# A change to a kernel

A Trainium2 kernel in raw Bass. Each change is traced through the code before it is run; then its result is given, and at the end why.

## The inputs

From the reference program:

~~~python
kernel_name = 'mk_vit_tower_postln_d4_tok_img1024_r4_c03c64'
~~~

The reference program's inputs, by name, type and shape:

~~~text
x: float32 [32, 3, 128, 128]
L0_tok_W: float32 [256, 768]
L0_tok_b: float32 [256]
L0_attn_qkv_w: float32 [768, 256]
L0_attn_q_norm_w: float32 [16]
L0_attn_q_norm_b: float32 [16]
L0_attn_k_norm_w: float32 [16]
L0_attn_k_norm_b: float32 [16]
L0_attn_proj_w: float32 [256, 256]
L0_attn_proj_b: float32 [256]
L0_ffn_norm_scale: float32 [256]
L0_ffn_w_router: float32 [8, 256]
L0_ffn_w_up: float32 [8, 1408, 256]
L0_ffn_w_down: float32 [8, 256, 704]
L1_attn_Wq: float32 [256, 256]
L1_attn_Wk: float32 [256, 256]
L1_attn_Wv: float32 [256, 256]
L1_attn_Wo: float32 [256, 256]
L1_attn_Wbet: float32 [256, 16]
L1_attn_Wf: float32 [256, 16]
L1_attn_norm_w: float32 [256]
L1_ffn_W_r: float32 [256, 256]
L1_ffn_W_k: float32 [256, 256]
L1_ffn_W_v: float32 [256, 256]
L1_ffn_mu_r: float32 [256]
L1_ffn_mu_k: float32 [256]
L2_attn_w_qkv: float32 [768, 256]
L2_attn_w_out: float32 [256, 256]
L2_ffn_controller: float32 [256, 16, 4]
L2_ffn_f1: float32 [256, 16, 4, 64]
L2_ffn_f2: float32 [16, 4, 64, 256]
L2_ffn_bias: float32 [16, 4, 64]
L3_attn_W: float32 [256, 256]
L3_attn_b: float32 [256]
L3_ffn_weight_int8: int8 [256, 256]
L3_ffn_weight_scale: float32 [256, 1]
L3_ffn_bias: float32 [256]
~~~

## The kernel

This version passes the check below. Parts that the changes do not touch are left out, as marked.

~~~python
from contextlib import ExitStack
import concourse.bass as bass
from concourse import mybir
ALU = mybir.AluOpType
ACT = mybir.ActivationFunctionType
AX = mybir.AxisListType
F32 = mybir.dt.float32
BF16 = mybir.dt.bfloat16
I32 = mybir.dt.int32
U32 = mybir.dt.uint32
I8 = mybir.dt.int8
P = 128
# ... lines 13 to 26 left out
E = 8
HID = 704
HIDC = -(-HID // P)
HLAST = HID - (HIDC - 1) * P
SLOTS = 40
USED = 2 * T + E - 1
# ... lines 33 to 38 left out
class Tally:
    def __init__(self, eng, sem, turn=0, per=0):
        self.eng, self.sem, self.base, self.n = eng, sem, turn * per, 0
    def mark(self, ins):
        ins.then_inc(self.sem, 1)
        self.n += 1
# ... lines 45 to 48 left out
def bcast(ap, axis, n):
    ap = ap.unsqueeze(axis)
    shape = [int(s) for s in ap.shape]
    shape[axis] = n
    return ap.to_broadcast(shape)
# ... lines 54 to 66 left out
def keep_warm(pe, out, ident, times):
    for _ in range(times):
        pe.matmul(out, ident, ident, start=True, stop=True, skip_group_check=True)
def transposes(pe, out, src, ident, chunks):
    for c in range(chunks):
        ins = pe.transpose(out[:, c, :], src[:, c * P:(c + 1) * P], ident)
# ... lines 73 to 119 left out
def attention_act(act, sem, turn, p, s, B, stage, scale):
# ... lines 121 to 129 left out
    if stage in ("exp_a", "exp_b"):
# ... lines 131 to 133 left out
        for k in range(2):
            r = 2 * half + k
            ins = act.activation(pt[:, r, :, :], B[r].rearrange("p (c n) -> p c n", c=HC), ACT.Exp, scale=scale)
# ... lines 137 to 143 left out
def attention_dve(dve, sem, turn, p, s, B, tally, stage):
# ... lines 145 to 154 left out
    if stage == "divide":
        dve.wait_ge(sem("o_made"), v)
        o = heads(B[1])
        tally.mark(dve.reciprocal(s["den"], o[:, :, HD]))
        tally.settle()
        dve.tensor_tensor(s["o"].rearrange("p (h x) -> p h x", h=HEADS), o[:, :, 0:HD], bcast(s["den"], 2, HD),
# ... lines 161 to 179 left out
        ins = pe.transpose(out[:, c * P:(c + 1) * P], probs[:, c * P:(c + 1) * P], ident)
# ... lines 181 to 205 left out
def vit_tower(nc, io, out):
    ctx = ExitStack()
    with ctx:
        def sb(name, shape, dt=F32, where=ctx):
            return where.enter_context(nc.sbuf_tensor(name, shape, dt))
        banks = ctx.enter_context(nc.psum_tensor("banks", [P, 8, 512], F32))
        H = sb("H", [P, T, D])
        ident = sb("ident", [P, P])
# ... lines 214 to 216 left out
        const_in = ctx.enter_context(nc.semaphore("routing_in"))
        xn_rows = nc.dram_tensor("xn_rows", (T * P, D), F32).ap()
        token_rows = nc.dram_tensor("token_rows", ((2 * T + USED) * P, D), F32).ap()
# ... lines 220 to 224 left out
        const = routing_constants(nc, ctx)
# ... lines 226 to 228 left out
        def fetch_constants(sp):
            for name in const:
                sp.dma_start(const[name][:], io[name]).then_inc(const_in, 16)
        embed_and_first_attention(nc, io, banks, H, ident, minus_half, loaded, scores_all, top, which, xn_rows, fetch_constants,
                                  first_constants)
        vit_rest(nc, io, banks, H, ident, ident_bf, minus_half, const, const_in, scores_all, top, which, gate, xn_rows,
# ... lines 235 to 238 left out
def embed_and_first_attention(nc, io, banks, H, ident, minus_half, loaded, scores_all, top, which, xn_rows, fetch_constants, first_constants):
    with ExitStack() as ctx:
        def sb(name, shape, dt=F32):
            return ctx.enter_context(nc.sbuf_tensor(name, shape, dt))
        sem = Sems(nc, ctx, "a")
# ... lines 244 to 307 left out
        with nc.Block() as block:
# ... lines 309 to 353 left out
            def _(pe):
# ... lines 355 to 445 left out
                def warm(bank, times):
                    def step(t):
                        keep_warm(pe, banks[:, bank, 0:P], ident[:, :], times.get(t, 0))
# ... lines 449 to 456 left out
            def _(act):
# ... lines 458 to 470 left out
                def exponent(t):
                    act.wait_ge(sem("shifted"), t + 1)
                    act.activation(probs[:, :], probs[:, :], ACT.Exp, scale=HD ** -0.5).then_inc(sem("probs"), 1)
                def head_guess(t):
# ... lines 475 to 477 left out
                    act.activation(log_var[:, :], hs[:, :], ACT.Ln, bias=head_eps[:, :], scale=1.0 / HD
                                   ).then_inc(sem("head_log"), 1)
                    act.wait_ge(sem("head_log"), t + 1)
                    act.activation(guess[:, :], log_var[:, :], ACT.Exp, scale=-0.5).then_inc(sem("head_guess"), 1)
# ... lines 482 to 498 left out
                def copy_qk(t):
                    act.wait_ge(sem("qkT_made"), t + 1)
                    act.activation(QT[:, :, :], halves(QKT[:, 0:D]), ACT.Identity, bias=head_w[:, 1:2],
                                   scale=head_w[:, 0:1]).then_inc(sem("qT_copied"), 1)
                    for e in range(2):
                        ins = act.activation(KT[:, :, :, e, :].rearrange("p c i k -> p (c i) k"),
                                             QKT[:, D:2 * D].rearrange("p (c k) -> p c k", k=TOK), ACT.Identity,
                                             bias=k_cols[:, 1, e:e + 1], scale=k_cols[:, 0, e:e + 1])
                    ins.then_inc(sem("kT_copied"), 1)
                def rms(t):
# ... lines 509 to 511 left out
                    act.activation(sq2[:, :], H[:, t, :], ACT.Square, accum_out=ss[:, :]).then_inc(sem("rms_sum"), 1)
# ... lines 513 to 518 left out
            def _(dve):
# ... lines 520 to 532 left out
                def shift(t):
# ... lines 534 to 539 left out
                    dve.tensor_tensor(by_head_key(probs[:, :]), scores_view(S), bcast(by_head(neg[:, :]), 3, TOK),
# ... lines 541 to 551 left out
                def normed(t):
                    dve.wait_ge(sem("ln_rstd"), t + 1)
                    dve.tensor_scalar(H[:, t, :], r[:, :], agg[:, 0:1], agg[:, 1:2], ALU.subtract, ALU.mult
                                      ).then_inc(sem("ln_done"), 1)
                def scale_heads(t):
                    dve.wait_ge(sem("head_guess"), t + 1)
                    dve.tensor_tensor(newton[:, :], guess[:, :], guess[:, :], ALU.mult).then_inc(sem("newton_a"), 1)
                    dve.wait_ge(sem("newton_a"), t + 1)
                    dve.wait_ge(sem("head_var"), t + 1)
                    dve.scalar_tensor_tensor(out=newton[:, :], in0=newton[:, :], scalar=-0.5, in1=head_var[:, :],
                                             op0=ALU.mult, op1=ALU.mult).then_inc(sem("newton_b"), 1)
                    dve.wait_ge(sem("newton_b"), t + 1)
                    dve.scalar_tensor_tensor(out=rstd[:, :], in0=newton[:, :], scalar=1.5, in1=guess[:, :],
                                             op0=ALU.add, op1=ALU.mult).then_inc(sem("head_rstd"), 1)
                    dve.wait_ge(sem("head_rstd"), t + 1)
                    if t:
                        dve.wait_ge(sem("qkT_made"), t)
                    dve.tensor_tensor(per_head(qk[:, :]), per_head(QK), bcast(rstd[:, :], 2, HD), ALU.mult
                                      ).then_inc(sem("qk_scaled"), 1)
                def copy_PT(t):
                    dve.wait_ge(sem("PT_made"), t + 1)
                    dve.tensor_copy(PT[:, 4:8, :].rearrange("p c n -> p (c n)"), PTB[:, 4 * P:8 * P]
                                    ).then_inc(sem("PT_high"), 1)
                def rms(t):
                    dve.wait_ge(sem("rms_sum"), t + 1)
                    dve.tensor_scalar(ss[:, :], ss[:, :], 1.0 / D, 1e-6, ALU.mult, ALU.add).then_inc(sem("rms_ready"), 1)
                def divide(t):
                    dve.wait_ge(sem("o_made"), t + 1)
                    dve.reciprocal(den[:, :], out_view(O)[:, :, HD]).then_inc(sem("den"), 1)
                    dve.wait_ge(sem("den"), t + 1)
                    if t:
                        dve.wait_ge(sem("oT_made"), t)
                    dve.tensor_tensor(per_head(o[:, :]), out_view(O)[:, :, 0:HD], bcast(den[:, :], 2, HD), ALU.mult
                                      ).then_inc(sem("o_divided"), 1)
                def scaled(t):
                    dve.wait_ge(sem("rms_rstd"), t + 1)
                    dve.scalar_tensor_tensor(out=xn_all[:, t, :], in0=H[:, t, :], scalar=ss[:, :], in1=rms_w[:, :],
                                             op0=ALU.mult, op1=ALU.mult).then_inc(sem("xn_made"), 1)
                def keep_scores(lo, hi):
                    dve.wait_ge(sem("routed"), hi)
                    dve.tensor_copy(scores_all[:, lo:hi, :].rearrange("p t e -> p (t e)"), ROUTED[:, lo * E:hi * E]
                                    ).then_inc(sem("scores_kept"), 1)
                    dve.wait_ge(sem("scores_kept"), 1 if hi < T else 2)
                    for t in range(lo, hi):
                        ins = dve.max(top[:, t, :], scores_all[:, t, :])
                    ins.then_inc(sem("tops"), 1)
                    dve.wait_ge(sem("tops"), 1 if hi < T else 2)
                    for t in range(lo, hi):
                        ins = dve.max_index(which[:, t, :], top[:, t, :], scores_all[:, t, :])
                    ins.then_inc(sem("choices"), 1)
                def first_scores(t):
                    if t == T - 1:
                        keep_scores(0, T - 2)
                dve.memset(minus_half[:, :], -0.5).then_inc(sem("half_set"), 1)
                dve.memset(head_eps[:, :], 1e-5).then_inc(sem("eps_set"), 1)
                for b in VB:
                    dve.memset(b[:], 0.0).then_inc(sem("VB_zero"), 1)
                dve.wait_ge(sem("VB_zero"), 2)
                for i, b in enumerate(VB):
                    for e in range(2):
                        ins = dve.memset(b[e * TOK:(e + 1) * TOK, :, :, e, HD], 1.0)
                ins.then_inc(sem("VB_cleared"), 1)
                dve.wait_ge(sem("second_weights"), 16 * len(second))
                heads = w_qkv[:, :, 0:2 * D].rearrange("p c (h x) -> p c h x", x=HD)
                dve.tensor_reduce(w_mean[:, :, :], heads, AX.X, ALU.add).then_inc(sem("w_sums"), 1)
                dve.wait_ge(sem("w_sums"), 1)
                dve.tensor_scalar(w_mean[:, :, :], w_mean[:, :, :], 1.0 / HD, None, ALU.mult).then_inc(sem("w_means"), 1)
                dve.wait_ge(sem("w_means"), 1)
                for c in range(DC):
                    ins = dve.tensor_tensor(heads[:, c, :, :], heads[:, c, :, :], bcast(w_mean[:, c, :], 2, HD),
                                            ALU.subtract)
                ins.then_inc(sem("weights_centred"), 1)
                dve.tensor_scalar(k_cols[:, 0, :], parity[:, :], head_w[:, 2:3], None, ALU.mult)
                dve.wait_ge(sem("k_bias_made"), 1)
                dve.tensor_scalar(k_cols[:, 1, :], parity[:, :], QKT[:, 0:1], None, ALU.mult).then_inc(sem("k_cols"), 1)
                dve.wait_ge(sem("first_weights"), 16 * len(first))
                dve.wait_ge(sem("third_weights"), 16 * len(third))
                ticks([(0, embedded), (2, add), (1, shift), (0, head_sums), (2, normed), (0, scale_heads), (1, copy_PT),
                       (2, rms), (1, divide), (1, first_scores), (2, scaled)])
                keep_scores(T - 2, T)
DEEP = 3
ROWS = 4
# ... lines 634 to 639 stand in the diff
    def sb(name, shape, dt=F32):
        return ctx.enter_context(nc.sbuf_tensor(name, shape, dt))
    return {"ramp": sb("ramp", [P, E]), "before": sb("before", [P, P], BF16), "ones": sb("ones", [P, P], BF16),
            "keep": sb("keep", [P, E * T]), "keep_e": sb("keep_e", [P, E]), "full": sb("full", [P, T]),
            "tile_no": sb("tile_no", [P, SLOTS]), "row_no": sb("row_no", [P, P]),
            "slot_start": sb("slot_start", [P, USED]), "pair_start": sb("pair_start", [P, PAIRS]),
            "lane": sb("lane", [P, 1]), "dump": sb("dump", [P, USED])}
def expert_layer(nc, ctx, sem, io, banks, ident, const, const_in, scores_all, top, which, gate, xn_rows, token_rows,
                 early_loads):
    def sb(name, shape, dt=F32):
        return ctx.enter_context(nc.sbuf_tensor(name, shape, dt))
    w_up = [sb(f"w_up{p}", [P, DC, 2 * HID]) for p in range(DEEP)]
    w_down = [sb(f"w_down{p}", [P, HIDC, D]) for p in range(DEEP)]
    rows = [sb(f"rows{p}", [P, D]) for p in range(ROWS)]
    rowsT = [sb(f"rowsT{p}", [P, DC, P]) for p in range(2)]
    silu = [sb(f"silu{p}", [P, HIDC, P]) for p in range(2)]
    hT = [sb(f"hT{p}", [P, HIDC, P]) for p in range(2)]
    res = [sb(f"res{p}", [P, D]) for p in range(KEPT)]
    which_f = sb("which_f", [P, T, 2])
    hot = sb("hot", [P, 2, T, E])
    both = sb("both", [P, T, E], BF16)
    shifted = sb("shifted", [P, T, E])
    total = sb("total", [P, T])
    tiles_before = sb("tiles_before", [P, E, T])
    per_tile = sb("per_tile", [P, E, T])
    cmp = sb("cmp", [P, E, T])
    need, ends, first = (sb(n, [P, E]) for n in ("need", "ends", "first"))
    where = sb("where", [P, T, E])
    picked = sb("picked", [P, 2, T, E])
    slot = sb("slot", [P, PAIRS])
    slot_at = sb("slot_at", [P, PAIRS])
    row = sb("row", [P, PAIRS])
    past = sb("past", [P, SLOTS, E])
    tile_f = sb("tile_f", [P, SLOTS])
    tile_at = sb("tile_at", [P, SLOTS], I32)
    row_hot = sb("row_hot", [P, PAIRS, P], BF16)
# ... lines 676 to 681 stand in the diff
    NAMES = banks[:, 6, 0:USED]
    UP = [banks[:, 3 * p:3 * p + 3, :].rearrange("p b n -> p (b n)")[:, 0:2 * HID] for p in range(2)]
    Y = banks[:, 6, 0:D]
    XT = banks[:, 7, 0:D]
    FULL = HIDC - 1
    def sync(sp):
        sp.wait_ge(sem("tile_at"), 1)
        for j in range(USED):
            p = j % DEEP
            e = sp.value_load(tile_at[0:1, j:j + 1], min_val=0, max_val=E - 1)
            if j == 1:
                sp.wait_ge(sem("rows0"), 16)
            if j >= DEEP:
                sp.wait_ge(sem("up_made"), j - DEEP + 1)
            sp.dma_start(w_up[p][:, :, :], io["up_w"][:, bass.ds(e, 1), :, :].rearrange("p e c n -> p (e c) n")
                         ).then_inc(sem(f"up_in{p}"), 16)
            if j == 8:
                early_loads(sp)
    def gpsimd(pool):
        def fetch_down(j):
            p = j % DEEP
            e = pool.value_load(tile_at[0:1, j:j + 1], min_val=0, max_val=E - 1)
            if j >= DEEP:
                pool.wait_ge(sem("y_made"), j - DEEP + 1)
            pool.dma_start(w_down[p][:, :, :],
                           io["down_w"][:, bass.ds(e, 1), :, :].rearrange("p e c n -> p (e c) n")
                           ).then_inc(sem(f"down_in{p}"), 16)
        def gather(j):
            if j >= ROWS:
                pool.wait_ge(sem("rowsT_made"), j - ROWS + 1)
            pool.indirect_dma_start(
                out=rows[j % ROWS][:, :], out_offset=None, in_=xn_rows,
                in_offset=bass.IndirectOffsetOnAxis(ap=source[:, j:j + 1].bitcast(U32), axis=0)
            ).then_inc(sem(f"rows{j % ROWS}"), 16)
        def send(j):
            pool.wait_ge(sem("y_copied"), j + 1)
            pool.indirect_dma_start(
                out=token_rows, out_offset=bass.IndirectOffsetOnAxis(ap=target[:, j:j + 1].bitcast(U32), axis=0),
# ... lines 720 to 725 stand in the diff
        gather(0)
        gather(1)
        fetch_down(1)
        gather(2)
# ... lines 730 to 739 stand in the diff
    def all_sent(eng):
        for p in range(KEPT):
            eng.wait_ge(sem(f"sent{p}"), 16 * len(range(p, USED, KEPT)))
    def tensor(pe):
        def turn_rows(j):
            pe.wait_ge(sem(f"rows{j % ROWS}"), 16 * (j // ROWS) + 16)
            if j:
                pe.wait_ge(sem("rowsT_copied"), j)
            transposes(pe, XT.rearrange("p (c n) -> p c n", c=DC), rows[j % ROWS], ident[:, :], DC
                       ).then_inc(sem("rowsT_made"), 1)
        def up(j):
            w, x, out = w_up[j % DEEP], rowsT[j % 2], UP[j % 2]
            pe.wait_ge(sem(f"up_in{j % DEEP}"), 16 * (j // DEEP) + 16)
            pe.wait_ge(sem("rowsT_copied"), j + 1)
            if j >= 2:
                pe.wait_ge(sem("h_made"), j - 1)
            for m in range(2 * FULL + 1):
                for c in range(DC):
                    ins = pe.matmul(out[:, m * P:(m + 1) * P], w[:, c, m * P:(m + 1) * P], x[:, c, :],
                                    start=(c == 0), stop=(c == 1))
                if m == 3:
                    ins.then_inc(sem("gate_made"), 1)
                if m == 7:
                    ins.then_inc(sem("tail_made"), 1)
            ins.then_inc(sem("up_made"), 1)
        def down(j):
            pe.wait_ge(sem(f"down_in{j % DEEP}"), 16 * (j // DEEP) + 16)
            pe.wait_ge(sem("h_made"), j + 1)
            if j:
                pe.wait_ge(sem("y_copied"), j)
            for c in range(HIDC):
                ins = pe.matmul(Y, hT[j % 2][:, c, :], w_down[j % DEEP][:, c, :], start=(c == 0), stop=(c == FULL))
            ins.then_inc(sem("y_made"), 1)
        pe.wait_ge(const_in, 16 * len(const))
        pe.wait_ge(sem("both_hot"), 1)
        m = both[:, :, :].rearrange("p t e -> p (t e)")
        pe.matmul(rank_bank, const["before"][:, :], m, start=True, stop=True)
        pe.matmul(total_bank, const["ones"][:, :], m, start=True, stop=True).then_inc(sem("ranks"), 1)
# ... lines 778 to 789 stand in the diff
        pe.wait_ge(sem("h_padded"), 2)
        for j in range(USED):
            if j + 2 < USED:
                turn_rows(j + 2)
            if j + 1 < USED:
                up(j + 1)
            down(j)
    def scalar(act):
        def copy_rows(j):
            act.wait_ge(sem("rowsT_made"), j + 1)
            if j >= 2:
                act.wait_ge(sem("up_made"), j - 1)
            act.copy(rowsT[j % 2][:, :, :].rearrange("p c n -> p (c n)"), XT).then_inc(sem("rowsT_copied"), 1)
        def gate_values(j):
            out, s = UP[j % 2], silu[j % 2]
            act.wait_ge(sem("gate_made"), j + 1)
            if j >= 2:
                act.wait_ge(sem("h_made"), j - 1)
            act.activation(s[:, 0:4, :].rearrange("p c n -> p (c n)"), out[:, 0:4 * P], ACT.Silu)
            act.wait_ge(sem("tail_made"), j + 1)
            act.activation(s[:, 4, :], out[:, 4 * P:5 * P], ACT.Silu)
            act.activation(s[0:HLAST, 5, :], out[HLAST:P, 5 * P:6 * P], ACT.Silu).then_inc(sem("silu"), 1)
        act.wait_ge(sem("scores_shifted"), 1)
        act.activation(shifted[:, :, :], shifted[:, :, :], ACT.Exp).then_inc(sem("scores_exp"), 1)
# ... lines 814 to 822 stand in the diff
        gate_values(0)
        for j in range(USED):
            if j + 2 < USED:
                copy_rows(j + 2)
            if j + 1 < USED:
                gate_values(j + 1)
    def choose_slots(dve, tally):
        tally.mark(dve.tensor_copy(which_f[:, :, :], which[:, :, 0:2]))
        tally.settle()
        dve.wait_ge(const_in, 16 * len(const))
        for k in range(2):
            tally.mark(dve.tensor_tensor(hot[:, k, :, :], bcast(const["ramp"][:, :], 1, T), bcast(which_f[:, :, k], 2, E),
                                         ALU.is_equal))
        tally.settle()
        dve.tensor_tensor(both[:, :, :], hot[:, 0, :, :], hot[:, 1, :, :], ALU.add).then_inc(sem("both_hot"), 1)
        dve.tensor_tensor(shifted[:, :, :], scores_all[:, :, :], bcast(top[:, :, 0], 2, E), ALU.subtract
                          ).then_inc(sem("scores_shifted"), 1)
        dve.tensor_tensor(gate[:, 1, :], top[:, :, 1], top[:, :, 0], ALU.subtract).then_inc(sem("tops_shifted"), 1)
        dve.wait_ge(sem("ranks"), 1)
        tally.mark(dve.tensor_copy(per_tile[:, :, :], total_bank.rearrange("p (t e) -> p e t", e=E)))
        tally.settle()
        tally.mark(dve.tensor_tensor_scan(tiles_before[:, :, :].rearrange("p e t -> p (e t)"), const["keep"][:, :],
                                          per_tile[:, :, :].rearrange("p e t -> p (e t)"), 0.0, ALU.mult, ALU.add))
        tally.settle()
        tally.mark(dve.tensor_tensor(cmp[:, :, :], bcast(tiles_before[:, :, T - 1], 2, T),
                                     bcast(const["full"][:, :], 1, E), ALU.is_gt))
        tally.settle()
        tally.mark(dve.tensor_reduce(need[:, :], cmp[:, :, :], AX.X, ALU.add))
        tally.mark(dve.tensor_tensor(tiles_before[:, :, :], tiles_before[:, :, :], per_tile[:, :, :], ALU.subtract))
        tally.settle()
        tally.mark(dve.tensor_tensor_scan(ends[:, :], const["keep_e"][:, :], need[:, :], 0.0, ALU.mult, ALU.add))
        tally.settle()
        tally.mark(dve.tensor_tensor(first[:, :], ends[:, :], need[:, :], ALU.subtract))
        tally.mark(dve.tensor_tensor(where[:, :, :], rank_bank.rearrange("p (t e) -> p t e", e=E),
                                     tiles_before[:, :, :].rearrange("p e t -> p t e"), ALU.add))
        tally.settle()
        tally.mark(dve.tensor_scalar(first[:, :], first[:, :], float(P), -MIDDLE, ALU.mult, ALU.add))
        tally.settle()
        tally.mark(dve.tensor_tensor(where[:, :, :], where[:, :, :], bcast(first[:, :], 1, T), ALU.add))
        tally.settle()
        for k in range(2):
            tally.mark(dve.tensor_tensor(picked[:, k, :, :], hot[:, k, :, :], where[:, :, :], ALU.mult))
        tally.settle()
        tally.mark(dve.tensor_reduce(slot[:, :].rearrange("p (k t) -> p k t", k=2), picked[:, :, :, :], AX.X, ALU.add))
        tally.settle()
    def choose_experts(dve, tally):
        tally.mark(dve.tensor_tensor(past[:, :, :], bcast(const["tile_no"][:, :], 2, E), bcast(ends[:, :], 1, SLOTS),
                                     ALU.is_ge))
        tally.settle()
# ... lines 872 to 889 stand in the diff
        dve.wait_ge(sem("names"), 1)
        tally.mark(dve.tensor_scalar(source[:, :], NAMES, float(T * P - 1), None, ALU.add))
        tally.settle()
        dve.tensor_scalar(source[:, :], source[:, :], T * P - 1, None, ALU.bitwise_and).then_inc(sem("source"), 1)
        tally.mark(dve.tensor_scalar(empty[:, :], NAMES, 0.0, None, ALU.is_equal))
        tally.settle()
        tally.mark(dve.tensor_tensor(empty[:, :], empty[:, :], const["dump"][:, :], ALU.mult))
        tally.settle()
        dve.scalar_tensor_tensor(out=target[:, :], in0=NAMES, scalar=-1.0, in1=empty[:, :], op0=ALU.add, op1=ALU.add
                                 ).then_inc(sem("target"), 1)
    def weigh_choices(dve, tally):
        dve.wait_ge(sem("scores_exp"), 1)
        dve.wait_ge(sem("tops_exp"), 1)
        tally.mark(dve.tensor_reduce(total[:, :], shifted[:, :, :], AX.X, ALU.add))
        tally.settle()
        tally.mark(dve.tensor_scalar(total[:, :], total[:, :], 2.0, None, ALU.mult))
        tally.settle()
        tally.mark(dve.reciprocal(gate[:, 0, :], total[:, :]))
        tally.settle()
        tally.mark(dve.tensor_tensor(gate[:, 1, :], gate[:, 1, :], gate[:, 0, :], ALU.mult))
        tally.settle()
    def vector(dve):
        def hidden(j):
            out, s, h = UP[j % 2], silu[j % 2], hT[j % 2]
            dve.wait_ge(sem("silu"), j + 1)
            if j >= 2:
                dve.wait_ge(sem("y_made"), j - 1)
            dve.tensor_tensor(h[0:HLAST, 5, :], out[0:HLAST, 5 * P:6 * P], s[0:HLAST, 5, :], ALU.mult)
            dve.tensor_tensor(h[:, 4, :], out[:, 6 * P:7 * P], s[:, 4, :], ALU.mult)
            dve.wait_ge(sem("up_made"), j + 1)
            dve.tensor_tensor(h[:, 0:4, :].rearrange("p c n -> p (c n)"), out[:, 7 * P:11 * P],
                              s[:, 0:4, :].rearrange("p c n -> p (c n)"), ALU.mult).then_inc(sem("h_made"), 1)
        def result(j):
            dve.wait_ge(sem("y_made"), j + 1)
            if j >= KEPT:
                dve.wait_ge(sem(f"sent{j % KEPT}"), 16 * (j // KEPT))
            dve.tensor_copy(res[j % KEPT][:, :], Y).then_inc(sem("y_copied"), 1)
        tally = Tally(dve, sem("dve_route"))
        choose_slots(dve, tally)
        name_rows(dve, tally)
        weigh_choices(dve, tally)
        hidden(0)
        for j in range(USED):
            if j + 1 < USED:
                hidden(j + 1)
            result(j)
    return {"sync": sync, "gpsimd": gpsimd, "tensor": tensor, "scalar": scalar, "vector": vector, "all_sent": all_sent}
EARLY = 3
def vit_rest(nc, io, banks, H, ident, ident_bf, minus_half, const, const_in, scores_all, top, which, gate, xn_rows,
             token_rows, spare):
    chains = {n: nc.dram_tensor(f"chains_{n}", (CG, P, HD * TOK), F32).ap() for n in "qkvo"}
    rates = nc.dram_tensor("rates", (CG, IMAGES // CG, HEADS, 2, TOK), F32).ap()
    inter = nc.dram_tensor("inter", (T * GPT, ME, D), F32).ap()
    with ExitStack() as ctx:
        def sb(name, shape, dt=F32):
            return ctx.enter_context(nc.sbuf_tensor(name, shape, dt))
        sem = Sems(nc, ctx, "f")
        for name in ([f"stored_o{g}" for g in range(CG)] + [f"o_in{p}" for p in range(SLOTS_IN)]
                     + [f"in{g}" for g in range(4)] + ["middle_weights", "cleared", "w_o_scaled"]):
            sem(name)
        arena = sb("arena", [P, ARENA])
        weights = middle_weights(arena)
        res_x = [sb(f"res_x{p}", [P, 4, D]) for p in range(3)]
        keep = middle_buffers(res_x)
        VB, x1T, oTc = keep
        w_o, o_norm = weights["delta_o_w"], weights["delta_norm_w"]
        def fetch_weights(sp):
            for name in weights:
                sp.dma_start(weights[name], io[name]).then_inc(sem("middle_weights"), 16)
        def load_o(sp, t):
            load_chains(sp, chains["o"], oTc, t, sem(f"o_in{t % SLOTS_IN}"))
        def first_load(i):
            def load(queue):
                queue.wait_ge(sem("stored_o0"), 16)
                load_image(queue, chains["o"], oTc, 0, i, sem("o_in0"))
            return load
        def clear(pool):
            for b in VB:
                pool.memset(b[:], 0.0).then_inc(sem("cleared"), 1)
            pool.memset(x1T[:, :, :, 0], 0.0).then_inc(sem("cleared"), 1)
# ... lines 970 to 980 left out
        with ExitStack() as work:
# ... lines 982 to 984 left out
            with ExitStack() as buffers:
                experts = expert_layer(nc, buffers, work_sem, io, banks, ident, const, const_in, scores_all, top, which, gate,
# ... lines 987 to 1041 left out
def delta_front_buffers(nc, ctx):
    def sb(name, shape, dt=F32):
        return ctx.enter_context(nc.sbuf_tensor(name, shape, dt))
# ... lines 1045 to 1050 left out
def delta_chain_buffers(nc, ctx):
    def sb(name, shape, dt=F32):
        return ctx.enter_context(nc.sbuf_tensor(name, shape, dt))
# ... lines 1054 to 1060 left out
def delta_layer(nc, sem, io, banks, H, ident, minus_half, token_rows, gate, chains, rates, front, chain, all_sent,
# ... lines 1062 to 1175 left out
    def tensor(pe):
# ... lines 1177 to 1243 left out
        keep_warm(pe, banks[:, 7, 0:P], ident[:, :], 42)
# ... lines 1245 to 1298 left out
        keep_warm(pe, banks[:, 4, 0:P], ident[:, :], 44)
    def scalar(act):
        def norm(t):
            act.wait_ge(sem("ln_shift"), t + 1)
            act.activation(H[:, t, :], H[:, t, :], ACT.Identity, bias=shift[:, t:t + 1],
                           scale=agg[:, t, 1:2]).then_inc(sem("ln_done"), 1)
# ... lines 1305 to 1327 left out
        def rates_of(g):
# ... lines 1329 to 1331 left out
            act.activation(rate_made[:, :], rate_bank(), ACT.Tanh, scale=0.5).then_inc(sem("rate_made"), 1)
# ... lines 1333 to 1340 left out
        def scaled_values(t, dst):
            for g in range(CG):
                ins = act.activation(dst[:, g, :], v[:, g, :, t], ACT.Copy, scale=rn[:, g, t:t + 1])
# ... lines 1344 to 1349 left out
        def fade(t, h):
# ... lines 1351 to 1354 left out
            for g in (2 * h, 2 * h + 1):
                ins = act.activation(S[t % 2][:, g, :, :].rearrange("p v k -> p (v k)"),
                                     S[(t + 1) % 2][:, g, :, :].rearrange("p v k -> p (v k)"), ACT.Copy,
                                     scale=rate[:, g, 1, t:t + 1])
# ... lines 1359 to 1368 left out
        def mean_out():
            act.wait_ge(sem("o_summed"), 1)
            act.activation(n2[:, :, summed_early], o_n2(), ACT.Identity, scale=1.0 / HD, bias=small[:, 0:1]
                           ).then_inc(sem("on_mean"), 1)
        def guess(at, n):
            act.activation(rn[:, :, at], n2[:, :, at], ACT.Ln).then_inc(sem("on_log"), 1)
            act.wait_ge(sem("on_log"), n)
            act.activation(rn[:, :, at], rn[:, :, at], ACT.Exp, scale=-0.5).then_inc(sem("on_guess"), 1)
# ... lines 1377 to 1478 left out
    def vector(dve):
# ... lines 1480 to 1494 left out
        def newton(x, y, z):
            once.mark(dve.tensor_tensor(z, y, y, ALU.mult))
            once.settle()
            once.mark(dve.scalar_tensor_tensor(out=z, in0=z, scalar=-0.5, in1=x, op0=ALU.mult, op1=ALU.mult))
            once.settle()
            once.mark(dve.scalar_tensor_tensor(out=y, in0=z, scalar=1.5, in1=y, op0=ALU.add, op1=ALU.mult))
            once.settle()
        def sum_keys(g):
# ... lines 1503 to 1506 left out
            once.mark(dve.tensor_scalar(n2[:, g, :], n2[:, g, :], 1e-12, None, ALU.add))
            once.settle()
            x, y = n2[:, g, :].bitcast(I32), rn[:, g, :].bitcast(I32)
            once.mark(dve.tensor_scalar(y, x, 1, None, ALU.logical_shift_right))
            once.settle()
            once.mark(dve.tensor_scalar(y, y, -1.0, float(0x5F3759DF), ALU.mult, ALU.add))
# ... lines 1513 to 1515 left out
        def scale_keys(g):
            dve.wait_ge(sem(f"rates{g}"), 16)
            once.mark(dve.tensor_scalar(rate[:, g, 1, :], rate[:, g, 1, :], 0.5, 0.5, ALU.mult, ALU.add))
            by_rate = f[:, 0, g % 2, :]
            once.settle()
            once.mark(dve.scalar_tensor_tensor(out=by_rate, in0=rn[:, g, :], scalar=-1.0, in1=rate[:, g, 1, :],
# ... lines 1522 to 1526 left out
            once.mark(dve.tensor_tensor(link[:, g, :], by_rate, rn[:, g, :], ALU.mult))
            once.settle()
            once.mark(dve.tensor_tensor(by_rate[:, 1:], link[:, g, 1:], rate[:, g, 1, 0:TOK - 1], ALU.mult))
            once.settle()
        def make_ka(g, a, b):
            once.mark(dve.tensor_tensor(ka[:, a:b, g, :].rearrange("p t d -> p d t"), k[:, g, :, a:b],
                                        bcast(f[:, 0, g % 2, a:b], 1, HD), ALU.mult))
# ... lines 1534 to 1541 left out
        def read_keys(t):
            if t >= 3:
                dve.wait_ge(sem("u_made"), t - 2)
            for h in range(2):
                dve.wait_ge(sem(f"state{h}"), t - 1)
                dve.tensor_tensor(prod[t % 2][:, halves[h], :, 0:HD], S[t % 2][:, halves[h], :, :],
                                  bcast(ka[:, t, halves[h], :], 2, HD), ALU.mult).then_inc(sem(f"prod_made{h}"), 1)
        def read_queries(j):
# ... lines 1550 to 1553 left out
            dve.tensor_tensor(products[:, n % 2, 0:DIRECT * HD, :, j % 2].rearrange("p (g v) k -> p g v k", g=DIRECT),
                              S[j % 2][:, 0:DIRECT, :, :], bcast(qt[:, j, 0:DIRECT, :], 2, HD), ALU.mult
                              ).then_inc(sem("q_made"), 1)
        def read_last(j):
# ... lines 1558 to 1560 left out
            once.mark(dve.tensor_tensor(prod[j % 2][:, :, :, 0:HD], S[j % 2], bcast(qt[:, j, :, :], 2, HD), ALU.mult))
# ... lines 1562 to 1584 left out
        for n, (a, b) in enumerate(LASTS):
            dve.wait_ge(sem("last_squared"), n + 1)
            once.mark(dve.tensor_reduce(n2[:, :, a:b], last_squares[n].rearrange("p g d t -> p g t d"), AX.X, ALU.add))
# ... lines 1588 to 1593 left out
        for g in range(CG):
            dve.tensor_tensor(o[:, g, :, :], o[:, g, :, :], bcast(rn[:, g, :], 1, HD), ALU.mult
                              ).then_inc(sem(f"normed_o{g}"), 1)
    def gpsimd(pool):
# ... lines 1598 to 1610 left out
        def read_copy(j):
# ... lines 1612 to 1615 left out
            pool.tensor_tensor(products[:, n % 2, DIRECT * HD:CG * HD, :, j % 2], Sc[j % 2],
                               bcast(qt[:, j, DIRECT, :], 1, HD), ALU.mult).then_inc(sem("q_copy_made"), 1)
# ... lines 1618 to 1632 left out
        def correct(t):
            pool.tensor_tensor(prod[t % 2][:, :, :, HD], u[(t + 1) % 2], bcast(link[:, :, t], 2, HD), ALU.mult
                               ).then_inc(sem("corrected"), 1)
        def make_outer(t):
            pool.tensor_tensor(outer[t % 2], bcast(kt[:, t, :, :], 2, HD), bcast(u[t % 2], 3, HD), ALU.mult
# ... lines 1638 to 1696 left out
def middle_layers(nc, io, banks, H, ident, ident_bf, minus_half, keep, perm_t, sel, weights, next_o, o_in, fetch_more):
    with ExitStack() as ctx:
        def sb(name, shape, dt=F32):
            return ctx.enter_context(nc.sbuf_tensor(name, shape, dt))
        sem = Sems(nc, ctx, "b")
# ... lines 1702 to 1753 left out
        with nc.Block() as block:
# ... lines 1755 to 1762 left out
            def _(pool):
                def difference(t):
# ... lines 1765 to 1769 left out
                    pool.tensor_tensor(diff[:, :, :, :].rearrange("p c i t -> p (c i) t"), now, old, ALU.subtract
# ... lines 1771 to 1784 left out
            def _(pe):
# ... lines 1786 to 1887 left out
                def warm(bank, times):
                    def step(t):
                        keep_warm(pe, banks[:, bank, 0:P], ident[:, :], times.get(t, 0))
                    return step
                end = T - 1
                keep_warm(pe, banks[:, 0, 0:P], ident[:, :], 3)
# ... lines 1894 to 1898 left out
            def _(act):
# ... lines 1900 to 1910 left out
                def gates(t):
# ... lines 1912 to 1915 left out
                    act.activation(kr[:, :, :], halves(K), ACT.Relu).then_inc(sem("k_relu"), 1)
                    act.activation(gate[:, :], R, ACT.Tanh, scale=0.5).then_inc(sem("r_gate"), 1)
# ... lines 1918 to 1922 left out
                def exponent(t):
                    act.wait_ge(sem("shifted"), t + 1)
                    act.activation(probs[:, :], probs[:, :], ACT.Exp, scale=HD ** -0.5).then_inc(sem("probs"), 1)
# ... lines 1926 to 1937 left out
                def copy_qk(t):
# ... lines 1939 to 1942 left out
                    for e in range(2):
                        ins = act.activation(KT[:, :, :, e, :].rearrange("p c i k -> p (c i) k"),
                                             QKT[:, D:2 * D].rearrange("p (c k) -> p c k", k=TOK), ACT.Copy,
                                             scale=parity[:, e:e + 1])
# ... lines 1947 to 1965 left out
            def _(dve):
# ... lines 1967 to 1974 left out
                def normed(n, dst, r, t):
                    dve.wait_ge(sem(f"ln{n}_rstd"), t + 1)
                    dve.tensor_scalar(dst, r[:, :], agg[n][:, 0:1], agg[n][:, 1:2], ALU.subtract, ALU.mult
# ... lines 1978 to 1992 left out
                def shift(t):
# ... lines 1994 to 1999 left out
                    dve.tensor_tensor(by_head_key(probs[:, :]), scores_view(S), bcast(by_head(neg[:, :]), 3, TOK),
# ... lines 2001 to 2009 left out
                def permutation(t):
# ... lines 2011 to 2016 left out
                    dve.tensor_tensor(perm_t[:, t, :].rearrange("p (g t) -> p g t", t=GROUP),
                                      logits[:, :].rearrange("p (g t) -> p g t", t=GROUP),
                                      bcast(best[:, :], 2, GROUP), ALU.is_equal).then_inc(sem("perm"), 1)
# ... lines 2020 to 2036 left out
                def divide(t):
# ... lines 2038 to 2042 left out
                    dve.tensor_tensor(per_head(o[:, :]), out_view(O)[:, :, 0:HD], bcast(den[:, :], 2, HD), ALU.mult
                                      ).then_inc(sem("o_divided"), 1)
                def spread_perm(t):
# ... lines 2046 to 2048 left out
                    dve.tensor_tensor(spread[t % 2][:, :, :], bcast(PERM[:, 0:ME], 1, 4), bcast(in_quad[:, :], 2, ME),
# ... lines 2050 to 2057 left out
def last_layers(nc, io, banks, H, ident, ident_bf, minus_half, sel, perm_t, f1, f2, f_in, inter, res, spare):
    with ExitStack() as ctx:
        def sb(name, shape, dt=F32):
            return ctx.enter_context(nc.sbuf_tensor(name, shape, dt))
        sem = Sems(nc, ctx, "z")
# ... lines 2063 to 2079 left out
        scale = sb("scale_q", [P, 1])
# ... lines 2081 to 2084 left out
        bias = sb("bias_q", [P, DC])
# ... lines 2086 to 2091 left out
        weights = [(w_lam, "lam_w"), (b_lam, "lam_b"), (w8, "int8_w"), (w_scale, "int8_scale"), (bias, "int8_b")]
# ... lines 2093 to 2118 left out
        with nc.Block() as block:
# ... lines 2120 to 2153 left out
            def _(pe):
# ... lines 2155 to 2234 left out
                def stay_warm(t):
                    keep_warm(pe, banks[:, 3, 0:P], ident[:, :], 2)
# ... lines 2237 to 2242 left out
                keep_warm(pe, banks[:, 0, 0:P], ident[:, :], 42)
                ticks([(0, mix_back), (4, turn_y), (2, lam_logits), (1, turn_x)], 4)
                keep_warm(pe, banks[:, 3, 0:P], ident[:, :], 18)
# ... lines 2246 to 2248 left out
                keep_warm(pe, banks[:, 3, 0:P], ident[:, :], 4)
                ticks([(0, turn_q), (1, int_sums), (2, turn_v), (0, stay_warm)], 2)
            @block.scalar
            def _(act):
                def relu(q):
# ... lines 2254 to 2256 left out
                    for j in range(2):
                        ins = act.activation(inner[q % 2][:, j, :], banks[:, q % 2, j * P:(j + 1) * P], ACT.Relu,
                                             bias=mote_bias[:, 2 * q + j:2 * q + j + 1])
# ... lines 2260 to 2267 left out
                def normed(n, dst, r, t):
                    act.wait_ge(sem(f"ln{n}_shift"), t + 1)
                    act.activation(dst, r, ACT.Identity, bias=shift[n][t % 2][:, :],
                                   scale=agg[n][t % 2][:, 1:2]).then_inc(sem(f"ln{n}_done"), 1)
# ... lines 2272 to 2281 left out
                def gate(t):
# ... lines 2283 to 2285 left out
                    for m in range(DC):
                        ins = act.activation(lam[t % 2][:, m, :, 1:TOK + 1], spread(lam_bank(t)[:, m * P:(m + 1) * P]),
                                             ACT.Sigmoid, bias=b_lam[:, m:m + 1])
# ... lines 2289 to 2291 left out
                def copy_qT(t):
# ... lines 2293 to 2296 left out
                    act.activation(flat(qT[t % 2]), q_bank(t), ACT.Identity, bias=unmagic[:, 0:1]
                                   ).then_inc(sem("qT_copied"), 1)
                def dequantize(t):
# ... lines 2300 to 2302 left out
                    for m in range(DC):
                        ins = act.activation(vT[t % 2][:, m, :], lam_bank(t)[:, m * P:(m + 1) * P], ACT.Identity,
                                             bias=bias[:, m:m + 1], scale=w_scale[:, m:m + 1])
                    ins.then_inc(sem("dequantized"), 1)
                def odd_third_norm(t):
                    if t % 2:
# ... lines 2309 to 2311 left out
                        act.activation(res_q[1], r3[1][:, :], ACT.Identity, bias=shift[3][1][:, :],
                                       scale=agg[3][1][:, 1:2]).then_inc(sem("third1"), 1)
# ... lines 2314 to 2326 left out
            def _(pool):
# ... lines 2328 to 2340 left out
                def steps_of_x(t):
# ... lines 2342 to 2345 left out
                    pool.tensor_tensor(segments(y[t % 2])[:, :, 1:TOK + 1], x_now[:, :, 0:TOK], x_now[:, :, 1:TOK + 1],
                                       ALU.subtract).then_inc(sem("stepped"), 1)
                def third_norm(t):
# ... lines 2349 to 2357 left out
                    pool.tensor_scalar(res_q[t % 2][:, :], r3[t % 2][:, :], agg[3][t % 2][:, 0:1],
                                       agg[3][t % 2][:, 1:2], ALU.subtract, ALU.mult).then_inc(sem("third0"), 1)
# ... lines 2360 to 2368 left out
            def _(dve):
# ... lines 2370 to 2425 left out
                dve.tensor_reduce(scale[:, :], banks[:, 2, 0:P], AX.X, ALU.max).then_inc(sem("largest_of_all"), 1)
                dve.wait_ge(sem("largest_of_all"), 1)
                dve.tensor_scalar(scale[:, :], scale[:, :], 1.0 / 127.0, 1e-5, ALU.mult, ALU.max
                                  ).then_inc(sem("scale"), 1)
                dve.wait_ge(sem("scale"), 1)
                dve.reciprocal(inv[:, :], scale[:, :]).then_inc(sem("inv"), 1)
                dve.wait_ge(sem("weights"), 16 * len(weights))
                dve.tensor_scalar(w_scale[:, :], w_scale[:, :], scale[:, 0:1], None, ALU.mult
# ... lines 2434 to 2442 left out
def laid_out_more(inputs, a, rows, wide, tok):
# ... lines 2444 to 2467 left out
    return {
# ... lines 2469 to 2482 left out
        "row_no": line(np.arange(P)),
        "slot_start": line(P * np.arange(USED)),
        "pair_start": line(P * np.arange(2 * T)),
        "lane": (tok[:, None] + 1).astype(np.float32),
        "dump": (2 * T * P + 1 + np.arange(USED)[None, :] * P + tok[:, None]).astype(np.float32),
# ... lines 2488 to 2558 left out
~~~

## The check

Each version is built for the chip and then run in the instruction-level simulator with its race detector on. The run must end, and the outputs must be finite and agree with the reference within bounds. A version can fail by a data race, a semaphore race, a deadlock, NaN or inf, wrong values, a read of memory that it has not written, or a refusal by the build. The simulator fills memory that was never written with NaN and refuses most reads of bytes that still belong to an earlier tile.

## Change 1, to the kernel above

~~~diff
--- before.py
+++ after.py
@@ -634,6 +634,7 @@
 KEPT = 8
 PAIRS = 2 * T
 LOT = PAIRS // 4
+ACT_LOT = 3
 MIDDLE = P / 2 - 0.5
 WHOLE = 1.5 * 2.0 ** 23 * P
 def routing_constants(nc, ctx):
@@ -676,6 +677,7 @@
     slot_hot = sb("slot_hot", [P, PAIRS, USED], BF16)
     named = sb("named", [P, 2, PAIRS, USED], BF16)
     empty = sb("empty", [P, USED])
+    distance = silu[0][:, :, :].rearrange("p c n -> p (c n)").bitcast(BF16)[:, 0:LOT * P].rearrange("p (i r) -> p i r", r=P)
     source = sb("source", [P, USED], I32)
     target = sb("target", [P, USED], I32)
     rank_bank, total_bank = banks[:, 0, 0:T * E], banks[:, 1, 0:T * E]
@@ -720,6 +722,9 @@
                 in_=res[j % KEPT][:, :], in_offset=None).then_inc(sem(f"sent{j % KEPT}"), 16)
         for p in range(2):
             pool.memset(hT[p][HLAST:P, FULL, :], 0.0).then_inc(sem("h_padded"), 1)
+        pool.wait_ge(sem("h_padded"), 2)
+        pool.wait_ge(const_in, 16 * len(const))
+        name_pairs(pool)
         pool.wait_ge(sem("tile_at"), 1)
         fetch_down(0)
         pool.wait_ge(sem("source"), 1)
@@ -730,10 +735,11 @@
         fetch_down(2)
         gather(3)
         pool.wait_ge(sem("target"), 1)
+        gather(4)
         for j in range(DEEP, USED):
+            if j + 2 < USED:
+                gather(j + 2)
             fetch_down(j)
-            if j + 1 < USED:
-                gather(j + 1)
             send(j - DEEP)
         for j in range(USED - DEEP, USED):
             send(j)
@@ -778,12 +784,15 @@
         pe.wait_ge(sem("pair_named"), 1)
         pe.wait_ge(sem("lane_named"), 1)
         for i in range(PAIRS):
-            if i % LOT == 0:
+            if i == ACT_LOT * LOT:
+                pe.wait_ge(sem("act_row_hot"), 1)
+            elif i % LOT == 0:
                 pe.wait_ge(sem("row_hot"), i // LOT + 1)
             for n in range(2):
                 ins = pe.matmul(NAMES, row_hot[:, i, :], named[:, n, i, :], start=(i == 0 and n == 0),
                                 stop=(i == PAIRS - 1 and n == 1))
         ins.then_inc(sem("names"), 1)
+        keep_warm(pe, banks[:, 2, 0:P], ident[:, :], 8)
         turn_rows(0)
         turn_rows(1)
         up(0)
@@ -814,9 +823,17 @@
         act.wait_ge(sem("tops_shifted"), 1)
         act.activation(gate[:, 1, :], gate[:, 1, :], ACT.Exp).then_inc(sem("tops_exp"), 1)
         act.wait_ge(const_in, 16 * len(const))
+        act.wait_ge(sem("row"), 1)
+        for i in range(LOT):
+            ins = act.activation(distance[:, i, :], const["row_no"][:, :], ACT.Square, scale=-1.0,
+                                 bias=row[:, ACT_LOT * LOT + i:ACT_LOT * LOT + i + 1])
+        ins.then_inc(sem("distance"), 1)
         act.wait_ge(sem("slot_hot"), 1)
         act.activation(named[:, 1, :, :], slot_hot[:, :, :], ACT.Copy, scale=const["lane"][:, 0:1]
                        ).then_inc(sem("lane_named"), 1)
+        act.wait_ge(sem("distance"), 1)
+        act.activation(row_hot[:, ACT_LOT * LOT:PAIRS, :], distance[:, :, :], ACT.Relu, scale=-1.0, bias=1.0
+                       ).then_inc(sem("act_row_hot"), 1)
         act.preload_act_table_set("silu_and_others")
         copy_rows(0)
         copy_rows(1)
@@ -872,18 +889,20 @@
         tally.mark(dve.tensor_reduce(tile_f[:, :], past[:, :, :], AX.X, ALU.add))
         tally.settle()
         dve.tensor_scalar(tile_at[:, :], tile_f[:, :], float(E - 1), None, ALU.min).then_inc(sem("tile_at"), 1)
+    def name_pairs(pool):
+        pool.wait_ge(sem("slot_hot"), 1)
+        pool.tensor_tensor(named[:, 0, :, :], slot_hot[:, :, :], bcast(const["pair_start"][:, :], 2, USED), ALU.mult
+                           ).then_inc(sem("pair_named"), 1)
     def name_rows(dve, tally):
         tally.mark(dve.tensor_scalar(slot_at[:, :], slot[:, :], WHOLE, WHOLE, ALU.add, ALU.subtract))
         tally.settle()
-        tally.mark(dve.scalar_tensor_tensor(out=row[:, :], in0=slot[:, :], scalar=MIDDLE, in1=slot_at[:, :], op0=ALU.add,
-                                            op1=ALU.subtract))
+        dve.scalar_tensor_tensor(out=row[:, :], in0=slot[:, :], scalar=MIDDLE, in1=slot_at[:, :], op0=ALU.add,
+                                 op1=ALU.subtract).then_inc(sem("row"), 1)
         dve.tensor_tensor(slot_hot[:, :, :], bcast(const["slot_start"][:, :], 1, PAIRS), bcast(slot_at[:, :], 2, USED),
                           ALU.is_equal).then_inc(sem("slot_hot"), 1)
         choose_experts(dve, tally)
-        dve.wait_ge(sem("slot_hot"), 1)
-        dve.tensor_tensor(named[:, 0, :, :], slot_hot[:, :, :], bcast(const["pair_start"][:, :], 2, USED), ALU.mult
-                          ).then_inc(sem("pair_named"), 1)
-        for i in range(4):
+        dve.wait_ge(sem("row"), 1)
+        for i in range(ACT_LOT):
             at = slice(i * LOT, (i + 1) * LOT)
             dve.tensor_tensor(row_hot[:, at, :], bcast(const["row_no"][:, :], 1, LOT), bcast(row[:, at], 2, P),
                               ALU.is_equal).then_inc(sem("row_hot"), 1)
~~~

### Trace

1. Hunks in order.
- `ACT_LOT = 3` added.
- `distance`: a BF16 view of `silu[0]`, no new space.
- `gpsimd`: waits on `h_padded` and `const_in`, then `name_pairs(pool)` before the `tile_at` wait.
- Pool loop: `gather(4)` before it, `gather(j + 2)` ahead of `fetch_down(j)`; touches `rows*` and `rowsT_made`.
- PE: lot 3 of `row_hot` waits on `act_row_hot`; eight warm matmuls go to bank 2.
- ACT: waits on `row`, writes `distance` by Square, then `row_hot[:, 24:32]` by Relu (sizes in step 2).
- `name_rows`: `row` gets its own semaphore, the pair product moves to Pool, the DVE loop runs 3 lots.

2. Sizes. The line defining T is left out. `USED = 2 * T + E - 1` must fit `SLOTS = 40`, and `bitwise_and` with `T * P - 1` needs a power of two, so T is at most 16. With T = 16: PAIRS 32, LOT 8, USED 39. `silu[0]` has 6*128 = 768 fp32 per partition, or 1536 bf16. `distance` takes 8*128 = 1024 of them, 2048 bytes, which are chunks 0 to 3. It fits, and a smaller T fits too. The `bitcast(BF16)` acts on a contiguous flattened view, so the element count doubles cleanly. The start address is that of an fp32 tensor, hence aligned.

3. Does the alias collide with the real `silu[0]`? The first other writer is `gate_values(0)` on ACT, after `act.wait_ge(sem("gate_made"), 1)`. `gate_made` comes from `up(0)`, which PE issues after `pe.wait_ge(sem("act_row_hot"), 1)`. That increment sits on the Relu that reads `distance`, so the read is complete. DVE reads `silu[0]` only after `silu` reaches 1. The overlay is closed in both directions.

4. Are the bytes of `distance` written before they are read? Eight activations, i = 0..7, write all 8*128 columns on all partitions. The last increments `distance`, and ScalarE's queue is strict FIFO, so the earlier seven are done as well. The Relu follows `act.wait_ge(sem("distance"), 1)`. Inputs: `row_no` is behind `const_in`; `row` columns 24..31 are behind `act.wait_ge(sem("row"), 1)`.

5. Values. `slot` is a half-integer (position minus 63.5), `slot_at` is a multiple of 128, and `row = slot + 63.5 - slot_at` is an exact integer 0..127; the old equality needed that too. Square computes (row - row_no)^2: 0 at the match, otherwise 1 to 16129. BF16 rounding keeps 0 at 0 and nothing at or above 1 falls below 1. Relu(1 - d) gives 1 at a match and 0 elsewhere, the same one-hot. The Trainium skill, in "ScalarE: Activation LUTs", gives square and relu a 1 ULP budget and performs scale and bias as one fused operation, so no small residue appears at these integers.

6. Operand legality on ACT. Square has an immediate scale and a [P,1] fp32 bias from SBUF, as `copy_qk` has. Relu has `bias=1.0` as a number. The engine takes immediates, but the printed code otherwise passes nonzero biases as tensors (such as `head_eps`), so the builder might need a registered constant. The printed lines do not decide this; 1.0 is a common constant. It remains a small risk. Relu and the other cheap functions are filler in the sets, and Silu's set is preloaded only afterwards.

7. PE waits over `row_hot`: i = 0 waits for 1, i = 8 for 2, i = 16 for 3, i = 24 takes the first branch and waits for `act_row_hot`. DVE's `for i in range(ACT_LOT)` gives exactly three increments and writes pairs 0..23. ACT writes 24..31. No lot is missing and none has two writers.

8. DVE's removed marks. `row` left the tally, so can a reader see it stale? DVE reads it after `dve.wait_ge(sem("row"), 1)`. `Tally.mark` increments `n` together with the semaphore, so dropping one mark removes one from both counts. `slot_hot` reads `slot_at`, settled before. `wait_ge(slot_hot)` left DVE together with its only consumer there.

9. `name_pairs` on Pool: SBUF operands only, `ALU.mult`, BF16 times a broadcast fp32 to BF16. Pool tensor_tensor with broadcasts appears elsewhere. `slot_hot` is waited on, `pair_start` is behind `const_in`, and PE waits for `pair_named`. Products are multiples of 128 below 4096, exact in BF16. ACT writes `named[:, 1]`, Pool writes `named[:, 0]`: disjoint. The function is defined after `gpsimd` in the same scope, and `gpsimd` is returned rather than called at once, so the name resolves.

10. Can the new waits close a cycle? DVE produces `row` and `slot_hot` before waiting for `names`. `names` needs Pool (`slot_hot`, `const_in`, its own two memsets) and ACT (`scores_shifted`, `tops_shifted`, `row`, `slot_hot`), all earlier in DVE order. `tile_at` does not need Pool. No cycle here.

11. Gather order. Before the loop: 0, 1, 2, 3, then `gather(4)`, which waits for `rowsT_made` >= 1. PE's `turn_rows(0)` needs `rows0` >= 16 from gather 0 only. Trip j = 3: `gather(5)` needs `rowsT_made` 2 from `turn_rows(1)`, issued ahead of `up(0)`; then `fetch_down(3)` needs `y_made` 1; `send(0)` needs `y_copied` 1. Trip j = 4: `gather(6)` needs 3, from PE's trip 0, `turn_rows(2)`, which needs `rowsT_copied` 2; copies 0 and 1 are free of `up_made`. Trip j = 20: `gather(22)` needs 19, `turn_rows(18)`, in PE trip 16, after `down(15)`, whose weights were fetched long before. Trip j = 36: `gather(38)` needs 35, `turn_rows(34)`, PE trip 32. Trips 37 and 38 gather nothing. Gathers 0..38 each occur once, without deadlock.

12. Is `rows` overwritten early, or can its counts mix? `gather(j)` waits for transpose j-4 to complete. That transpose waited for the full count of gather j-4, so each semaphore has one DMA in flight. SP's `rows0` >= 16 cannot be met by parts of gather 4, since gather 4 follows a completed gather 0. `res` still waits on `sent*`; `result(8)` needs `send(0)`, which is issued on trip 3.

13. Warm matmuls on bank 2. `rank_bank` and `total_bank` are banks 0 and 1, NAMES is bank 6, XT bank 7. The next writer is `up(0)` on the same engine in order, starting with `start=True`. DVE reads NAMES in bank 6 meanwhile, a different bank. `down(0)` writes bank 6 only after `h_made` 1, which DVE gives after `target`. No collision.

14. Weighing. No race, cycle or unwritten read was found. The riskiest new access is ACT's use of `silu[0]` as `distance`, closed by `pe.wait_ge(sem("act_row_hot"), 1)` ahead of every `gate_made`. What remains is builder acceptance of the numeric Relu bias and the narrowing bitcast, neither shown to fail. The forecast is that the version passes.

Verdict before the run: it passes the check (chance of passing: 87 in 100).

### Result

The version passed the check. It also gave the right result on a Trainium2 chip.

## Why change 1 passed

A near version read memory that it had not written, or went out of bounds:

~~~text
RuntimeError: Attempt to read data for sbuf tensor tile_at (id: 128) accessed memory that's uninitialized
~~~

From that version to this one:

~~~diff
--- before.py
+++ after.py
@@ -726,4 +726,5 @@
         pool.wait_ge(const_in, 16 * len(const))
         name_pairs(pool)
+        pool.wait_ge(sem("tile_at"), 1)
         fetch_down(0)
         pool.wait_ge(sem("source"), 1)
~~~

The change puts `name_pairs(pool)` before Pool's first read of `tile_at`. It passes because `pool.wait_ge(sem("tile_at"), 1)` still stands between `name_pairs(pool)` and `fetch_down(0)`, whose `pool.value_load(tile_at[0:1, j:j + 1], ...)` reads that tensor. The waits before it are no substitute. `name_pairs` waits for `slot_hot`, which DVE increments before `choose_experts(dve, tally)`; only the end of `choose_experts` writes `tile_at`. So Pool can pass `slot_hot` while `tile_at` is still unwritten.

The near version differs only by lacking that wait, and its message names `tile_at` as uninitialized. The reader was likely the load in `fetch_down(0)`, since SP has its own `sp.wait_ge(sem("tile_at"), 1)`. The rule comes from the code and the message: with no barrier between, each engine must itself wait before reading what another wrote.

The other new accesses are ordered too. `distance` lies over `silu[0]`, but the first `gate_made` comes from PE after `pe.wait_ge(sem("act_row_hot"), 1)`, and that increment sits on the Relu reading `distance`. `row` has its own semaphore, awaited by ACT and DVE. Each `gather(j)` from 4 on waits for `rowsT_made` at j - 3.

The trace in hindsight. The forecast was right, and its closures of the alias, the `row` handoff and the gather order (steps 3, 4, 8, 11 and 12) hold. One detail of step 6 is false: `copy_qk` does not pair an immediate scale with its tensor bias, since its scale is the tensor `head_w[:, 0:1]`; a printed line with that pairing is in `mean_out` (`scale=1.0 / HD, bias=small[:, 0:1]`). The verdict does not depend on it. The gap: step 1 notes that the new work stands "before the `tile_at` wait", and step 10 says that `tile_at` does not need Pool, but no step checks that Pool's `value_load` is covered by that wait, or that `slot_hot` would not cover it. The near version failed exactly there. Step 8 takes `settle` from left-out lines; step 2 derives T at most 16 from the bound on `USED`. The result settles the doubt of steps 6 and 14: the build accepted `bias=1.0` and the bitcast, and the chip run gave right values.

To carry over. When work with its own wait is inserted ahead of a register load such as `value_load`, check that the same engine still waits for the loaded tensor's own semaphore, and where the producer raises each one: here `slot_hot` rises before `tile_at` is written.
